# A change to a kernel

A Trainium2 kernel in raw Bass. Each change is traced through the code before it is run; then its result is given, and at the end why.

## The inputs

From the reference program:

~~~python
kernel_name = 'mk_decoder_preln_d1_seqx_r4_f9e012'
~~~

The reference program's inputs, by name, type and shape:

~~~text
x: float32 [1, 2048, 256]
ctx_1024: float32 [1, 1601, 256]
mask_BxSxS2_bf1: bool [1, 2048, 1601]
L0_attn_Wq: float32 [256, 256]
L0_attn_bq: float32 [256]
L0_attn_Wv: float32 [256, 256]
L0_attn_bv: float32 [256]
L0_attn_anomaly_matrix: float32 [256, 256]
L0_xattn_Wq: float32 [256, 256]
L0_xattn_Wkv: float32 [256, 512]
L0_xattn_Wo: float32 [256, 256]
L0_ffn_W1: float32 [4, 256, 1024]
L0_ffn_b1: float32 [4, 1024]
L0_ffn_W2: float32 [4, 1024, 256]
L0_ffn_b2: float32 [4, 256]
L0_ffn_Wg: float32 [256, 4]
L0_ffn_bg: float32 [4]
~~~

## The kernel

This version passes the check below. Parts that the changes do not touch are left out, as marked.

~~~python
from contextlib import ExitStack
import numpy as np
import concourse.bass as bass
from concourse import mybir
ALU = mybir.AluOpType
ACT = mybir.ActivationFunctionType
AX = mybir.AxisListType
F32 = mybir.dt.float32
F32R = mybir.dt.float32r
F16 = mybir.dt.float16
BF16 = mybir.dt.bfloat16
U8 = mybir.dt.uint8
I32 = mybir.dt.int32
U32 = mybir.dt.uint32
P = 128
N = 2048
D = 256
C = D // P
T = N // P
M = 1601
H = 4
HD = D // H
KB = 402
MP = 4 * KB
MC = -(-M // P)
MLAST = M - (MC - 1) * P
NB = N // 512
E = 4
DF = 1024
FC = DF // P
EPS = 1e-5
PAD_BIAS = -3.38e38
MAX_CAP = 3.0e38
MASKED = 3.4e38
REGION = N + P
SPARE = E * REGION
REC = D + 4
BLOCKS = T + E - 1
XROWS = SPARE + E * P
V_TOP = 4096.0
XHALF = 2 * 512
RING = 4
NOBODY = 65536.0
LOOP = False
DBG = False
def split_groups(h):
    return [range(g, min(g + 4, MC)) for g in range(0, MC, 4)]
XG = split_groups(0)
NG = len(XG)
STEPS = ([("x", 2, 2), ("x", 2, 3)] + [("x", 3, g) for g in range(4)] + [("s", g) for g in range(4)]
         + [("x", h, g) for h in (0, 1) for g in range(4)] + [("x", 2, 0), ("x", 2, 1)])
SMALL = {0: ("xn",), 1: ("xq",), 2: ("qs",), 8: ("o",), 10: ("wo",), 14: ("x3",), 16: ("gate",), 18: ("rank",)}
USES = [use for n, step in enumerate(STEPS) for use in ([step, SMALL[n]] if n in SMALL else [step])]
assert len(USES) % 2 == 0
def stage_of(use):
    if use[0] == "s":
        return 0
    if use[0] in ("xn", "xq", "qs") or (use[0] == "x" and (use[1] < 2 or use[1:] in ((2, 0), (2, 1)))):
        return 1
    return 2
def active(use, j):
    return 0 <= j - stage_of(use) < T
def previous_use(use, j):
    k = USES.index(use)
    bank = k % 2
    for back in range(3):
        order = USES[:k] if back == 0 else USES
        for at in range(len(order) - 1, -1, -1):
            if at % 2 == bank and active(USES[at], j - back):
                return USES[at], back
    return None, 0
def build(nc, io):
    with ExitStack() as ctx:
        emit(nc, io, ctx)
def emit(nc, io, ctx):
    def sb(name, shape, dt, on=None):
        return (on or ctx).enter_context(nc.sbuf_tensor(name, shape, dt))
    def sem(name):
        return ctx.enter_context(nc.semaphore(name))
    u_dram = nc.dram_tensor("u_dram", [T, P, 2 * C, P], F32, kind="Internal").ap()
    rows_dram = nc.dram_tensor("rows_dram", [XROWS, REC], F32, kind="Internal").ap()
    scores = ctx.enter_context(nc.psum_tensor("scores", [P, 4, 512], F32))
    flip = ctx.enter_context(nc.psum_tensor("flip", [P, 2, 512], F32))
    self_out = ctx.enter_context(nc.psum_tensor("self_out", [P, 512], F32))
    cross_out = ctx.enter_context(nc.psum_tensor("cross_out", [P, 512], F32))
    ident = sb("ident", [P, P], F32)
    barrier = sb("barrier", [P, 4], F32)
    below = sb("below", [P, P], BF16)
    ones = sb("ones", [P, P], BF16)
    minus_half = sb("minus_half", [P, T], F32)
    plus_half = sb("plus_half", [P, T], F32)
    token = sb("token", [P, 1], F32)
    expert_w = sb("expert_w", [P, E], F32)
    seen = sb("seen", [P, E], F32)
    norms = sb("norms", [P, T], F32)
    v_scale = sb("v_scale", [P, 2], F32)
    bg_row = sb("bg_row", [P, E], F32)
    wg = sb("wg", [P, C, E], F32)
    wq_cross = sb("wq_cross", [P, 2, C, D], F32R)
    wo_cross = sb("wo_cross", [P, 2, C, D], F32R)
    region_base = sb("region_base", [P, E], F32)
    lane = sb("lane", [P, 1], F32)
    sixteenth = sb("sixteenth", [P, E, T], F32)
    block_no = sb("block_no", [P, 2, BLOCKS], F32)
    ffn = ExitStack()
    w1s = sb("w1s", [P, 2, C, E * DF], F32R, ffn)
    w2s = sb("w2s", [P, 2, FC, E * D], F32R, ffn)
    w_stage = sb("w_stage", [P, 2, C * DF], F32, ffn)
    b1_row = sb("b1_row", [P, E * DF], F32, ffn)
    b2_row = sb("b2_row", [P, E * D], F32, ffn)
    rows = sb("rows", [P, RING, REC], F32, ffn)
    xn_f = sb("xn_f", [P, D], F32, ffn)
    xt_f = sb("xt_f", [P, 2, C, P], F32R, ffn)
    hidden = sb("hidden", [P, DF], F32, ffn)
    ht = sb("ht", [P, 2, FC, P], F32R, ffn)
    base_f = sb("base_f", [P, D], F32, ffn)
    out_f = sb("out_f", [P, 2, D], F32, ffn)
    who = sb("who", [P, RING, 1], U32, ffn)
    bs_f = sb("bs_f", [P, 6], F32, ffn)
    mv_f = sb("mv_f", [P, 2], F32, ffn)
# ... lines 121 to 129 left out
    ffn.close()
    keep = ctx.enter_context(ExitStack())
    keys_self = sb("keys_self", [P, 2, C, N], F32R, keep)
    vals_self = sb("vals_self", [P, T, 2, D], F32R, keep)
# ... lines 134 to 171 left out
    x1_old = sb("x1_old", [P, D], F32, loop)
    xn = sb("xn", [P, D], F32, loop)
    xt = sb("xt", [P, 2, C, P], F32R, loop)
    qs = sb("qs", [P, H, 2, HD], F32R, loop)
    qt = sb("qt", [P, H, P], F32R, loop)
    o_sum = sb("o_sum", [P, H, HD], F32, loop)
# ... lines 178 to 259 left out
    coef_step = sem("coef_step")
    x1_ready = sem("x1_ready")
    stats1 = sem("stats1")
    rstd1 = sem("rstd1")
# ... lines 264 to 310 left out
    s_pads = sem("s_pads")
    s_pad_ok = sem("s_pad_ok")
    s_dbg = sem("s_dbg")
    attention_done = sem("attention_done")
    pad_dest = sem("pad_dest")
    pad_dest_i = sem("pad_dest_i")
    pads_out = sem("pads_out")
    table_step = sem("table_step")
    table_ready = sem("table_ready")
    w_loaded = [sem("w_loaded_even"), sem("w_loaded_odd")]
    b_loaded = sem("b_loaded")
    w_hi = sem("w_hi")
    w_lo = sem("w_lo")
    rows_loaded = sem("rows_loaded")
    f_stats = sem("f_stats")
    f_mean = sem("f_mean")
    f_eps = sem("f_eps")
    f_rstd = sem("f_rstd")
    f_xn = sem("f_xn")
    f_who = sem("f_who")
    f_x_flipped = sem("f_x_flipped")
    f_xt_hi = sem("f_xt_hi")
    f_xt_lo = sem("f_xt_lo")
    f_h = sem("f_h")
    f_bias = sem("f_bias")
    f_gelu = sem("f_gelu")
    f_h_flipped = sem("f_h_flipped")
    f_ht_hi = sem("f_ht_hi")
    f_ht_lo = sem("f_ht_lo")
    f_y = sem("f_y")
    f_base = sem("f_base")
    f_out = sem("f_out")
    f_stored = sem("f_stored")
    done = {
        "s": lambda u, t: (s_lo, 4 * t + u[1] + 1),
        "x": lambda u, t: (x_lo, 16 * t + 4 * u[1] + u[2] + 1),
        "xn": lambda u, t: (xt_lo, t + 1),
        "xq": lambda u, t: (qs_lo, t + 1),
        "qs": lambda u, t: (qt_ready, t + 1),
        "o": lambda u, t: (ot_lo, t + 1),
        "wo": lambda u, t: (x2_ready, t + 1),
        "x3": lambda u, t: (x3t_ready, t + 1),
        "gate": lambda u, t: (logits_ready, t + 1),
        "rank": lambda u, t: (rank_used, t + 1),
    }
    def bank(use):
        return USES.index(use) % 2
    GROUPS = N // 512
    block = ctx.enter_context(nc.Block())
    def run_pipeline(eng, body):
        for j in (0, 1):
            body(j, j)
        if LOOP:
            with eng.Fori(2, T - 1) as j:
                body(j, 5)
        else:
            for j in range(2, T - 1):
                body(j, j)
        for j in (T - 1, T, T + 1):
            body(j, j)
    def run_blocks(eng, body):
        body(0, 0)
        if LOOP:
            with eng.Fori(1, BLOCKS - 1 - RING, RING) as b:
                for n in range(RING):
                    body(b + n, 1 + n + RING)
        else:
            for b in range(1, BLOCKS - 2):
                body(b, b)
        for b in (BLOCKS - 2, BLOCKS - 1, BLOCKS):
            body(b, b)
    @block.sync
    def _(sp):
        sp.dma_start(x_all[:, :, :], io["x"].rearrange("(t p) d -> p t d", p=P)).then_inc(s_x_in, 16)
        for n, w in enumerate(("WqT", "AT", "WvT")):
            sp.dma_start(w_raw[:, n, :, :], io[w].rearrange("(c p) n -> p c n", p=P)).then_inc(s_w0, 16)
        sp.dma_start(bq_col[:, :], io["bq"].rearrange("(c p) -> p c", p=P), allow_slow_non_contiguous=True).then_inc(s_w0, 16)
        sp.dma_start(bv_row[:, :], bass.AP(io["bv"].tensor, 0, [[0, P], [1, D]])).then_inc(s_w0, 16)
        sp.dma_start(bg_row[:, :], bass.AP(io["bg"].tensor, 0, [[0, P], [1, E]])).then_inc(s_w0, 16)
        sp.dma_start(wg[:, :, :], io["Wg"].rearrange("(c p) e -> p c e", p=P)).then_inc(s_w0, 16)
        for g in range(GROUPS):
            sp.wait_ge(s_ulo, C * (g + 1))
            sp.wait_ge(s_uhi, C * (g + 1))
# ... lines 394 to 408 left out
        def loads_a(t):
            sp.dma_start(u_tile[:, :, :].bitcast(F32), u_dram[bass.ds(t, 1), :, :, :].rearrange("a p c s -> p (a c) s")).then_inc(u_loaded, 16)
        def loads_x(t):
            sp.dma_start(x_tile[:, :], io["x"][bass.ds(t * P, P), :]).then_inc(x_loaded, 16)
        def loads_m(t):
            sp.dma_start(mask_tile[:, :], io["mask"][bass.ds(t * P, P), :]).then_inc(mask_loaded, 16)
# ... lines 415 to 417 left out
        def body(j, k):
            if 1 <= k <= T - 1:
                sp.wait_ge(bias_ready, j)
                loads_m(j)
            if k < T - 1:
                sp.wait_ge(scores_ready, 4 * j + 4)
                loads_a(j + 1)
                sp.wait_ge(x1_ready, j + 1)
                loads_x(j + 1)
        run_pipeline(sp, body)
        sp.wait_ge(attention_done, 3)
        sp.wait_ge(routed, 16 * T)
        for n in range(2 * E):
# ... lines 431 to 434 left out
            if n < E:
                sp.dma_start(w_stage[:, n % 2, :].rearrange("p (c n) -> p c n", c=C),
                             io["W1"][e].rearrange("(c p) n -> p c n", p=P)).then_inc(w_loaded[n % 2], 16)
            else:
                sp.dma_start(w_stage[:, n % 2, :].rearrange("p (c n) -> p c n", c=FC),
                             io["W2"][e].rearrange("(c p) n -> p c n", p=P)).then_inc(w_loaded[n % 2], 16)
# ... lines 441 to 446 left out
        def load_rows(b, k):
            if k >= 1:
                sp.wait_ge(rows_loaded, 16 * b)
            row = sp.value_load(table[0:1, 0, bass.ds(b, 1)], min_val=0, max_val=XROWS - P)
            sp.dma_start(rows[:, k % RING, :], rows_dram[bass.ds(row, P), :]).then_inc(rows_loaded, 16)
        for b in range(2):
            load_rows(b, b)
        def blocks(b, k):
            if k < BLOCKS - 2:
                if k >= 2:
                    sp.wait_ge(f_base, b - 1)
                    sp.wait_ge(f_who, b - 1)
                load_rows(b + 2, k + 2)
# ... lines 460 to 462 left out
    def _(pool):
# ... lines 464 to 507 left out
        def body(j, k):
# ... lines 509 to 515 left out
            if b:
                if c:
                    pool.wait_ge(record_filled, j - 1)
                pool.wait_ge(x1_ready, j)
                pool.wait_ge(s_pads, 4)
                pool.tensor_copy(x1_old[:, :], x1[:, :]).then_inc(x1_copied, 1)
# ... lines 522 to 554 left out
            def norm(b, k):
                pool.wait_ge(f_eps, b + 1)
                pool.tensor_tensor(rs_f[:, 1:2], rs_f[:, 0:1], minus_half[:, 0:1], ALU.pow).then_inc(f_rstd, 1)
                if k >= RING:
                    pool.wait_ge(f_stored, 16 * (b - RING + 1))
                pool.wait_ge(rows_loaded, 16 * (b + 1))
                pool.wait_ge(s_pads, 4)
                pool.tensor_copy(who[:, k % RING, :], rows[:, k % RING, D:D + 1]).then_inc(f_who, 1)
# ... lines 563 to 579 left out
    def _(pe):
        def three(out, lhs, rhs, first=True, last=True):
            n = 0
            for c in range(C):
                for a, b in ((0, 0), (0, 1), (1, 0)):
                    mm = pe.matmul(out, lhs(a, c), rhs(b, c), start=(n == 0 and first), stop=(n == 3 * C - 1 and last))
                    n += 1
            return mm
        pe.wait_ge(s_const, 15)
        NS = 3
        for g in range(GROUPS):
            for c in range(C):
# ... lines 592 to 594 left out
                for n in range(4):
                    tr = pe.transpose(flip[:, c, n * P:(n + 1) * P], x_all[:, 4 * g + n, c * P:(c + 1) * P], ident[:, :])
                tr.then_inc(s_ptf, 1)
            if g == 0:
                pe.wait_ge(s_wsplit_lo, NS)
            pe.wait_ge(s_ptlo, C * (g + 1))
            for o in range(C):
                if g:
                    pe.wait_ge(s_qlo, C * (g - 1) + o + 1)
                three(scores[:, o, :], lambda a, c: w_self[:, 0, a, c, o * P:(o + 1) * P],
                      lambda b, c: xt_pro[:, b, c, :]).then_inc(s_q, 1)
            for n in range(4):
                if g and n % 2 == 0:
                    pe.wait_ge(s_vt, 4 * (g - 1) + n + 2)
                three(scores[:, 2 + n // 2, (n % 2) * D:(n % 2 + 1) * D] , lambda a, c: xt_pro[:, a, c, n * P:(n + 1) * P],
                      lambda b, c: w_self[:, 2, b, c, :]).then_inc(s_v, 1)
            for o in range(C):
                pe.wait_ge(s_qlo, C * (g + 1))
                if g:
                    pe.wait_ge(s_ulo, C * (g - 1) + o + 1)
                out = self_out if o == 0 else cross_out
                three(out[:, :], lambda a, c: w_self[:, 1, a, c, o * P:(o + 1) * P],
                      lambda b, c: keys_self[:, b, c, g * 512:(g + 1) * 512]).then_inc(s_u, 1)
        pe.wait_ge(s_vt, 4 * GROUPS)
        n_k = 0
        for g in range(4):
            pe.wait_ge(s_w2lo, 4)
            pe.wait_ge(s_ctxlo, g + 1)
            for h in range(H):
                if g:
                    pe.wait_ge(s_klo, H * (g - 1) + h + 1)
                three(scores[:, h, 0:KB], lambda a, c: wk_dup[:, a, c, h, :, :],
                      lambda b, c: ctx_t[:, b, c, g * KB:(g + 1) * KB]).then_inc(s_k, 1)
        for m in range(MC):
            rows = P if m < MC - 1 else MLAST
            if m >= 2:
                pe.wait_ge(s_vxf, m - 1)
            three(flip[0:rows, m % 2, 0:D], lambda a, c: ctx_t[:, a, c, m * P:m * P + rows],
                  lambda b, c: wv_cross[:, b, c, :]).then_inc(s_vx, 1)
        pe.wait_ge(s_pro1, 6)
        def wait_bank(use, j, k):
            before, back = previous_use(use, k)
            if before is not None:
                s, v = done[before[0]](before, j - back - stage_of(before))
                pe.wait_ge(s, v)
        def self_scores(j, k, n):
            if n == 0:
                pe.wait_ge(u_loaded, 16 * (j + 1))
            if k >= 2:
                pe.wait_ge(xmax_a if n < 2 else xmax, 4 * (j - 1))
            elif k == 1:
                pe.wait_ge(self_exp, 1 + n // 2)
            three(scores[:, n, :], lambda a, c: u_tile[:, a * C + c, :],
                  lambda b, c: keys_self[:, b, c, n * 512:(n + 1) * 512]).then_inc(scores_ready, 1)
        def self_flip(j, k, g):
            use = ("s", g)
            if g % 2 == 0:
                pe.wait_ge(self_exp, 2 * j + g // 2 + 1)
            wait_bank(use, j, k)
            for n in range(4):
                m = 4 * g + n
                tr = pe.transpose(flip[:, bank(use), n * P:(n + 1) * P], exp_self[:, m * P:(m + 1) * P], ident[:, :])
            tr.then_inc(s_flipped, 1)
        def self_values(j, k, g):
            pe.wait_ge(s_lo, 4 * j + g + 1)
            if g == 0 and k >= 1:
                pe.wait_ge(x1_ready, j)
            for n in range(4):
                m = 4 * g + n
                for a, b in ((0, 0), (0, 1), (1, 0)):
                    mm = pe.matmul(self_out[:, 0:D], ps_self[:, g % 2, a, n * P:(n + 1) * P], vals_self[:, m, b, :],
                                   start=(m == 0 and a == 0 and b == 0), stop=(m == T - 1 and a == 1))
            mm.then_inc(s_used, 1)
        def cross_scores(j, k, h, half):
            if h == 0 and half == 0:
                pe.wait_ge(qt_ready, j)
            if h == 0 and k < T:
                pe.wait_ge(self_exp, 2 * j + half + 1)
            if h > 0 or k >= T:
                pe.wait_ge(xmax if half else xmax_a, 4 * (j - 1) + h)
            for n in (2 * half, 2 * half + 1):
                for part in range(2):
                    mm = pe.matmul(scores[:, n, 0:KB], qt[:, h, :], keys_cross[:, part, h, n * KB:(n + 1) * KB],
                                   start=(part == 0), stop=(part == 1))
            mm.then_inc(xs_ready, 1)
        def cross_flip(j, k, h, g):
            use = ("x", h, g)
            t = j - stage_of(use)
            if g % 2 == 0:
                pe.wait_ge(xexp, 8 * t + 2 * h + g // 2 + 1)
            wait_bank(use, j, k)
            for n, m in enumerate(XG[g]):
                rows = P if m < MC - 1 else MLAST
                tr = pe.transpose(flip[0:rows, bank(use), n * P:(n + 1) * P], exp_cross[:, h % 2, m * P:m * P + rows], ident[:, :])
            tr.then_inc(x_flipped, 1)
        def cross_values(j, k, h, g):
            t = j - (2 if (h, g) == STEPS[-1][1:] else stage_of(("x", h, g)))
            pe.wait_ge(x_lo, 16 * t + 4 * h + g + 1)
            if h == 0 and g == 0 and k >= 2:
                pe.wait_ge(o_summed, t)
            for n, m in enumerate(XG[g]):
                rows = P if m < MC - 1 else MLAST
                pe.matmul(cross_out[:, h * P:(h + 1) * P], ps_cross[0:rows, g % 2, 0, n * P:(n + 1) * P],
                          vals_cross[0:rows, m, h, :, :], start=(m == 0), stop=False, skip_group_check=True)
                mm = pe.matmul(cross_out[:, h * P:h * P + HD], ps_cross[0:rows, g % 2, 1, n * P:(n + 1) * P],
                               vals_cross[0:rows, m, h, 0, :], start=False, stop=(m == MC - 1), skip_group_check=True)
            mm.then_inc(x_used, 1)
        def small(use, j, k, ready, value, filled, work):
            pe.wait_ge(ready, value)
            wait_bank(use, j, k)
            work(flip[:, bank(use), :]).then_inc(filled, 1)
        def flip_row(src):
            def work(out):
                for c in range(C):
                    tr = pe.transpose(out[:, c * P:(c + 1) * P], src[:, c * P:(c + 1) * P], ident[:, :])
                return tr
            return work
        def flip_queries(out):
            for h in range(H):
                tr = pe.transpose(out[:, h * P:(h + 1) * P], qs[:, h, :, :].bitcast(F32), ident[:, :])
            return tr
        def gate(out):
            for c in range(C):
                mm = pe.matmul(out[:, 0:E], x3t[:, c, :], wg[:, c, :], start=(c == 0), stop=(c == C - 1))
            return mm
        def rank(out):
            pe.matmul(out[:, 0:E], below[:, :], onehot16[:, :], start=True, stop=True)
            return pe.matmul(out[:, E:2 * E], ones[:, :], onehot16[:, :], start=True, stop=True)
        def body(j, k):
            a, b, c = k < T, 1 <= k <= T, k >= 2
            if c:
                cross_flip(j, k, 2, 2)
            if b:
                small(("xn",), j, k, xn_ready, j, xn_flipped, flip_row(xn))
            if a:
                self_scores(j, k, 0)
# ... lines 731 to 733 left out
            if b:
                small(("xq",), j, k, xt_lo, j, q_ready,
                      lambda out: three(out[:, 0:D], lambda a, c: xt[:, a, c, :], lambda b, c: wq_cross[:, b, c, :]))
            if a:
                self_scores(j, k, 1)
# ... lines 739 to 741 left out
            if b:
                small(("qs",), j, k, qs_lo, j, q_flipped, flip_queries)
            if a:
                self_scores(j, k, 2)
# ... lines 746 to 782 left out
            if c:
                small(("wo",), j, k, ot_lo, j - 1, wo_ready,
                      lambda out: three(out[:, 0:D], lambda a, c: ot[:, a, c, :], lambda b, c: wo_cross[:, b, c, :]))
            if a:
                self_values(j, k, 3)
# ... lines 788 to 796 left out
            if c:
                small(("x3",), j, k, xn3_ready, j - 1, x3_flipped, flip_row(xn3))
            if b:
                cross_scores(j, k, 2, 1)
# ... lines 801 to 804 left out
            if c:
                small(("gate",), j, k, x3t_ready, j - 1, gate_ready, gate)
            if b:
                cross_scores(j, k, 3, 0)
# ... lines 809 to 813 left out
            if c:
                small(("rank",), j, k, onehot_ready, j - 1, rank_ready, rank)
            if b:
                cross_values(j, k, 1, 3)
# ... lines 818 to 822 left out
        def flip_x(b, k):
            pe.wait_ge(f_xn, b + 1)
            for c in range(C):
                tr = pe.transpose(self_out[:, c * P:(c + 1) * P], xn_f[:, c * P:(c + 1) * P], ident[:, :])
            tr.then_inc(f_x_flipped, 1)
        def blocks(b, k):
            if k == 0:
                flip_x(0, 0)
            if k >= 1:
                for n in range(2):
                    pe.wait_ge(f_gelu, 2 * (b - 1) + n + 1)
                    for c in range(4):
                        f = 4 * n + c
                        tr = pe.transpose(flip[:, n, c * P:(c + 1) * P], hidden[:, f * P:(f + 1) * P], ident[:, :])
                    tr.then_inc(f_h_flipped, 1)
            if k < BLOCKS:
# ... lines 839 to 842 left out
                for n in range(2):
                    three(scores[:, n, :], lambda a, c: xt_f[:, a, c, :],
                          lambda p, c: w1s[:, p, c, bass.ds(off + n * 512, 512)]).then_inc(f_h, 1)
            if k < BLOCKS - 1:
                flip_x(b + 1, k + 1)
            if k >= 1:
# ... lines 849 to 853 left out
                for f in range(FC):
                    if f % 4 == 0:
                        pe.wait_ge(f_ht_lo, 2 * (b - 1) + f // 4 + 1)
                    for a, p in ((0, 0), (0, 1), (1, 0)):
                        mm = pe.matmul(cross_out[:, 0:D], ht[:, a, f, :], w2s[:, p, f, bass.ds(off2, D)],
                                       start=(f == 0 and a == 0 and p == 0), stop=(f == FC - 1 and a == 1))
                mm.then_inc(f_y, 1)
        run_blocks(pe, blocks)
    @block.scalar
    def _(act):
        def copy(out, in_, **kw):
            return act.activation(out, in_, ACT.Copy, **kw)
        act.wait_ge(s_w0, 16 * 7)
        for n in range(3):
            copy(w_self[:, n, 0, :, :], w_raw[:, n, :, :]).then_inc(s_wsplit_hi, 1)
        for g in range(GROUPS):
            for c in range(C):
                act.wait_ge(s_ptf, C * g + c + 1)
                if g:
                    act.wait_ge(s_v, 4 * g)
                    act.wait_ge(s_q, C * g)
                copy(xt_pro[:, 0, c, :], flip[:, c, :]).then_inc(s_pthi, 1)
            for o in range(C):
                act.wait_ge(s_q, C * g + o + 1)
# ... lines 878 to 882 left out
            for o in range(C):
                act.wait_ge(s_u, C * g + o + 1)
                if g:
                    act.wait_ge(s_u_st, 16 * g)
                out = self_out if o == 0 else cross_out
                act.activation(u_out[:, :, o, :], out[:, :].rearrange("p (t s) -> p t s", t=4), ACT.Copy,
                               scale=1.0 / 16.0).then_inc(s_uhi, 1)
# ... lines 890 to 906 left out
        for m in range(MC):
            rows = P if m < MC - 1 else MLAST
            act.wait_ge(s_vx, m + 1)
            if m == MC - 1:
                act.wait_ge(s_vall, 1)
            copy(v_f32[0:rows, m, :], flip[0:rows, m % 2, 0:D]).then_inc(s_vxf, 1)
        act.wait_ge(s_vsc, 4)
        for m in range(MC):
# ... lines 915 to 920 left out
        def cross_hi(j, k, h, g):
            use = ("x", h, g)
            t = j - stage_of(use)
            act.wait_ge(x_flipped, 16 * t + 4 * h + g + 1)
            if h + g + k > 3 + 0:
                pass
            w = len(XG[g]) * P
            rows = P if g < NG - 1 else MLAST
            if not (k == 1 and h == 0 and g < 2):
                act.wait_ge(x_used, 16 * t + 4 * h + g - 1)
            copy(ps_cross[0:rows, g % 2, 0, 0:w], flip[0:rows, bank(use), 0:w]).then_inc(x_hi, 1)
        def self_hi(j, k, g):
            act.wait_ge(s_flipped, 4 * j + g + 1)
            if not (k == 0 and g < 2):
                act.wait_ge(s_used, 4 * j + g - 1)
            copy(ps_self[:, g % 2, 0, :], flip[:, bank(("s", g)), :]).then_inc(s_hi, 1)
        def body(j, k):
            a, b, c = k < T, 1 <= k <= T, k >= 2
            if c:
                cross_hi(j, k, 2, 2)
            if b:
                act.wait_ge(xn_flipped, j)
                copy(xt[:, 0, :, :], flip[:, bank(("xn",)), 0:D].rearrange("p (c s) -> p c s", c=C)).then_inc(xt_hi, 1)
            if c:
                cross_hi(j, k, 2, 3)
            if b:
                act.wait_ge(q_ready, j)
                if k >= 2:
                    act.wait_ge(q_flipped, j - 1)
                copy(qs[:, :, 0, :], flip[:, bank(("xq",)), 0:D].rearrange("p (h d) -> p h d", h=H)).then_inc(qs_hi, 1)
            if c:
                cross_hi(j, k, 3, 0)
            if b:
                act.wait_ge(q_flipped, j)
                if k >= 2:
                    act.wait_ge(xs_ready, 8 * (j - 1))
                act.activation(qt[:, :, :], flip[:, bank(("qs",)), :].rearrange("p (h s) -> p h s", h=H), ACT.Copy,
                               scale=HD ** -0.5).then_inc(qt_ready, 1)
            if c:
                cross_hi(j, k, 3, 1)
                cross_hi(j, k, 3, 2)
            if a:
                act.wait_ge(self_max, j + 1)
                if k >= 1:
                    act.wait_ge(s_used, 4 * j)
                    act.wait_ge(x1_ready, j)
                act.activation(exp_self[:, 0:N // 2].rearrange("p (n s) -> p n s", n=NB // 2), scores[:, 0:NB // 2, :], ACT.Exp,
                               bias=sneg[:, 0:1], accum_out=sden[:, 0:1]).then_inc(self_exp, 1)
# ... lines 969 to 977 left out
            if c:
                act.wait_ge(o_flipped, j - 1)
                copy(ot[:, 0, :, :], flip[:, bank(("o",)), 0:D].rearrange("p (c s) -> p c s", c=C)).then_inc(ot_hi, 1)
            if b:
                cross_exp(j, k, 0, 0)
# ... lines 983 to 993 left out
            if c:
                act.wait_ge(x3_flipped, j - 1)
                if k > 2:
                    act.wait_ge(gate_ready, j - 2)
                copy(x3t[:, :, :], flip[:, bank(("x3",)), 0:D].rearrange("p (c s) -> p c s", c=C)).then_inc(x3t_ready, 1)
            if b:
                cross_hi(j, k, 1, 1)
# ... lines 1001 to 1008 left out
        def cross_exp(j, k, h, half):
            if half == 0:
                act.wait_ge(xmax, 4 * (j - 1) + h + 1)
                if h == 0 and k >= 2:
                    act.wait_ge(o_step, 3 * (j - 1))
            cols = slice(XHALF, MP) if half else slice(0, XHALF)
            act.activation(exp_cross[:, h % 2, cols], exp_cross[:, h % 2, cols], ACT.Exp, bias=xneg[:, h % 2, 1:2],
                           scale=-1.0, accum_out=xden[:, half, h:h + 1]).then_inc(xexp, 1)
# ... lines 1017 to 1021 left out
        for n in range(2 * E):
            e = n % E
            act.wait_ge(w_loaded[n % 2], 16 * (n // 2 + 1))
            if n < E:
                copy(w1s[:, 0, :, e * DF:(e + 1) * DF], w_stage[:, n % 2, :].rearrange("p (c n) -> p c n", c=C)).then_inc(w_hi, 1)
            else:
                copy(w2s[:, 0, :, e * D:(e + 1) * D], w_stage[:, n % 2, :].rearrange("p (c n) -> p c n", c=FC)).then_inc(w_hi, 1)
        def blocks(b, k):
            def x_hi_f(b):
                act.wait_ge(f_x_flipped, b + 1)
                copy(xt_f[:, 0, :, :], self_out[:, 0:D].rearrange("p (c s) -> p c s", c=C)).then_inc(f_xt_hi, 1)
            def gelu(b, n):
                act.wait_ge(f_bias, 2 * b + n + 1)
                cols = slice(n * 512, (n + 1) * 512)
                act.activation(hidden[:, cols], hidden[:, cols], ACT.Gelu).then_inc(f_gelu, 1)
            if k == 0:
                x_hi_f(0)
            if k >= 1:
                for n in range(2):
                    act.wait_ge(f_h_flipped, 2 * (b - 1) + n + 1)
                    if k >= 2:
                        act.wait_ge(f_y, b - 1)
                    copy(ht[:, 0, 4 * n:4 * n + 4, :], flip[:, n, :].rearrange("p (c s) -> p c s", c=4)).then_inc(f_ht_hi, 1)
            if k < BLOCKS:
                gelu(b, 0)
# ... lines 1047 to 1052 left out
    def _(dve):
        def low(out, full, hi):
            return dve.tensor_tensor(out, full, hi, ALU.subtract)
        dve.wait_ge(s_x_in, 16)
        for t in range(T):
# ... lines 1058 to 1079 left out
        for g in range(GROUPS):
            for c in range(C):
                dve.wait_ge(s_pthi, C * g + c + 1)
                low(xt_pro[:, 1, c, :], flip[:, c, :], xt_pro[:, 0, c, :].bitcast(F32)).then_inc(s_ptlo, 1)
            for o in range(C):
                dve.wait_ge(s_qhi, C * g + o + 1)
# ... lines 1086 to 1102 left out
            for o in range(C):
                dve.wait_ge(s_uhi, C * g + o + 1)
                out = self_out if o == 0 else cross_out
                dve.scalar_tensor_tensor(out=u_out[:, :, C + o, :], in0=out[:, :].rearrange("p (t s) -> p t s", t=4),
                                         scalar=1.0 / 16.0, in1=u_out[:, :, o, :].bitcast(F32), op0=ALU.mult,
# ... lines 1108 to 1149 left out
        def cross_lo(j, k, h, g):
            use = ("x", h, g)
            t = j - stage_of(use)
            w = len(XG[g]) * P
            rows = P if g < NG - 1 else MLAST
            dve.wait_ge(x_hi, 16 * t + 4 * h + g + 1)
            low(ps_cross[0:rows, g % 2, 1, 0:w], flip[0:rows, bank(use), 0:w], ps_cross[0:rows, g % 2, 0, 0:w]).then_inc(x_lo, 1)
        def self_lo(j, k, g):
            dve.wait_ge(s_hi, 4 * j + g + 1)
            low(ps_self[:, g % 2, 1, :], flip[:, bank(("s", g)), :], ps_self[:, g % 2, 0, :].bitcast(F32)).then_inc(s_lo, 1)
        def part_max(j, k, n):
            dve.wait_ge(scores_ready, 4 * j + n + 1)
            dve.tensor_reduce(smax[:, n:n + 1], scores[:, n, :], AX.X, ALU.max).then_inc(max_part, 1)
        def cross_max(j, k, h, half):
            dve.wait_ge(xs_ready, 8 * (j - 1) + 2 * h + half + 1)
            if half == 0:
                if h == 0:
                    dve.wait_ge(bias_ready, j)
                if h >= 2 or k >= 2:
                    dve.wait_ge(x_flipped, 16 * (j - 1) + 4 * (h - 1))
            else:
                dve.wait_ge(xmax_a, 4 * (j - 1) + h + 1)
            cols = slice(2 * half * KB, 2 * (half + 1) * KB)
            dve.tensor_tensor_reduce(exp_cross[:, h % 2, cols].rearrange("p (n s) -> p n s", n=2),
                                     scores[:, 2 * half:2 * half + 2, 0:KB],
                                     mask_bias[:, cols].rearrange("p (n s) -> p n s", n=2), -1.0,
                                     xneg[:, h % 2, 0:1] if half else MAX_CAP, ALU.add, ALU.min,
                                     xneg[:, h % 2, half:half + 1]).then_inc(xmax if half else xmax_a, 1)
        def body(j, k):
            a, b, c = k < T, 1 <= k <= T, k >= 2
            if c:
                cross_lo(j, k, 2, 2)
            if b:
                dve.wait_ge(xt_hi, j)
                low(xt[:, 1, :, :], flip[:, bank(("xn",)), 0:D].rearrange("p (c s) -> p c s", c=C),
                    xt[:, 0, :, :].bitcast(F32)).then_inc(xt_lo, 1)
            if a:
# ... lines 1187 to 1189 left out
            if b:
                dve.wait_ge(qs_hi, j)
                low(qs[:, :, 1, :], flip[:, bank(("xq",)), 0:D].rearrange("p (h d) -> p h d", h=H),
                    qs[:, :, 0, :].bitcast(F32)).then_inc(qs_lo, 1)
            if a:
                part_max(j, k, 1)
# ... lines 1196 to 1232 left out
            if c:
                dve.wait_ge(ot_hi, j - 1)
                low(ot[:, 1, :, :], flip[:, bank(("o",)), 0:D].rearrange("p (c s) -> p c s", c=C),
                    ot[:, 0, :, :].bitcast(F32)).then_inc(ot_lo, 1)
            if b:
# ... lines 1238 to 1250 left out
            if c:
                dve.wait_ge(wo_ready, j - 1)
                dve.wait_ge(record_filled, j - 1)
                dve.tensor_tensor(record[:, 0:D], flip[:, bank(("wo",)), 0:D], record[:, 0:D], ALU.add).then_inc(x2_ready, 1)
            if a:
                dve.wait_ge(coef_step, 2 * j + 2)
# ... lines 1257 to 1260 left out
                dve.scalar_tensor_tensor(out=x1[:, :], in0=self_out[:, 0:D], scalar=scoef[:, 1:2], in1=x_tile[:, :],
                                         op0=ALU.mult, op1=ALU.add).then_inc(x1_ready, 1)
                dve.wait_ge(x1_ready, j + 1)
                dve.bn_stats(bs1[:, :], x1[:, :]).then_inc(stats1, 1)
            if c:
# ... lines 1266 to 1272 left out
            if a:
                dve.wait_ge(mean1, j + 1)
                dve.tensor_scalar(rs1[:, 0:1], mv1[:, 1:2], EPS, None, ALU.add).then_inc(stats1, 1)
            if c:
                dve.wait_ge(stats3, 2 * (j - 1) - 1)
                dve.bn_aggr(mv3[:, :], bs3[:, :]).then_inc(mean3, 1)
                dve.wait_ge(mean3, j - 1)
                dve.tensor_scalar(rs3[:, 0:1], mv3[:, 1:2], EPS, None, ALU.add).then_inc(stats3, 1)
            if b:
                cross_lo(j, k, 0, 2)
            if a:
                dve.wait_ge(rstd1, j + 1)
                dve.tensor_scalar(xn[:, :], x1[:, :], mv1[:, 0:1], rs1[:, 1:2], ALU.subtract, ALU.mult).then_inc(xn_ready, 1)
            if c:
                dve.wait_ge(rstd3, j - 1)
                dve.tensor_scalar(xn3[:, :], record[:, 0:D], mv3[:, 0:1], rs3[:, 1:2], ALU.subtract,
                                  ALU.mult).then_inc(xn3_ready, 1)
            if b:
                cross_lo(j, k, 0, 3)
                cross_max(j, k, 2, 0)
                cross_lo(j, k, 1, 0)
                cross_max(j, k, 2, 1)
                cross_lo(j, k, 1, 1)
                cross_lo(j, k, 1, 2)
            if c:
                gates(j, k, 0)
            if b:
                cross_lo(j, k, 1, 3)
            if c:
                gates(j, k, 1)
            if b:
                cross_max(j, k, 3, 0)
            if c:
                gates(j, k, 2)
            if b:
                cross_lo(j, k, 2, 0)
                cross_max(j, k, 3, 1)
                cross_lo(j, k, 2, 1)
            if c:
                ranks(j, k)
        def gates(j, k, part):
            def after(n):
                dve.wait_ge(gate_step, 6 * (j - 2) + n)
            if part == 0:
                dve.wait_ge(gate_ready, j - 1)
                dve.tensor_tensor(logits[:, :], flip[:, bank(("gate",)), 0:E], bg_row[:, :], ALU.add).then_inc(logits_ready, 1)
                dve.wait_ge(logits_ready, j - 1)
                dve.tensor_reduce(gsc[:, 0, 0:1], logits[:, :], AX.X, ALU.max).then_inc(gate_step, 1)
            elif part == 1:
                after(1)
                dve.scalar_tensor_tensor(out=gsc[:, 1, :], in0=logits[:, :], scalar=gsc[:, 0, 0:1], in1=expert_w[:, :],
                                         op0=ALU.is_equal, op1=ALU.mult).then_inc(gate_step, 1)
                after(2)
                dve.tensor_reduce(gsc[:, 2, 0:1], gsc[:, 1, :], AX.X, ALU.max).then_inc(gate_step, 1)
            else:
                after(3)
                dve.tensor_scalar(gsc[:, 3, 0:1], gsc[:, 2, 0:1], 0.0, float(E), ALU.is_equal, ALU.mult).then_inc(gate_step, 1)
                after(4)
                dve.tensor_tensor(gsc[:, 4, 0:1], gsc[:, 3, 0:1], gsc[:, 2, 0:1], ALU.add).then_inc(gate_step, 1)
                after(5)
                dve.tensor_scalar(onehot[:, :], expert_w[:, :], gsc[:, 4, 0:1], None, ALU.is_equal).then_inc(gate_step, 1)
                after(6)
                if k > 2:
                    dve.wait_ge(rank_ready, j - 2)
                dve.tensor_copy(onehot16[:, :], onehot[:, :]).then_inc(onehot_ready, 1)
        def ranks(j, k):
            dve.wait_ge(rank_ready, j - 1)
            dve.tensor_tensor(rank_e[:, :], flip[:, bank(("rank",)), 0:E], seen[:, :], ALU.add).then_inc(rank_added, 1)
            dve.wait_ge(rank_added, j - 1)
            dve.tensor_tensor(seen[:, :], flip[:, bank(("rank",)), E:2 * E], seen[:, :], ALU.add).then_inc(rank_used, 1)
            dve.tensor_tensor_reduce(gsc[:, 5, :], rank_e[:, :], onehot[:, :], 1.0, 0.0, ALU.mult, ALU.add,
                                     dest[:, 0:1]).then_inc(dest_step, 1)
            dve.wait_ge(dest_step, j - 1)
            if k > 2:
                dve.wait_ge(routed, 16 * (j - 2))
            dve.tensor_copy(dest_i[:, :], dest[:, :]).then_inc(dest_ready, 1)
        run_pipeline(dve, body)
        dve.wait_ge(s_pads, 4)
        dve.wait_ge(rank_used, T)
        dve.tensor_scalar(pad_f[:, 0:E], seen[:, :], lane[:, 0:1], None, ALU.add).then_inc(pad_dest, 1)
        dve.wait_ge(pad_dest, 1)
        dve.tensor_copy(pad_i[:, 0:E], pad_f[:, 0:E]).then_inc(pad_dest_i, 1)
        dve.wait_ge(pad_dest_i, 1)
        dve.wait_ge(pads_out, 16 * E)
        dve.tensor_copy(barrier[:, 1:2], ident[:, 0:1]).then_inc(attention_done, 2)
        dve.wait_ge(attention_done, 3)
        steps = [0]
        def step(op):
            steps[0] += 1
            op.then_inc(table_step, 1)
            dve.wait_ge(table_step, steps[0])
        step(dve.tensor_tensor(count[:, :], seen[:, :], region_base[:, :], ALU.subtract))
        step(dve.tensor_tensor(over[:, :, :], count[:, :].unsqueeze(2).broadcast_to([P, E, T]), sixteenth[:, :, :], ALU.is_gt))
        step(dve.tensor_reduce(need[:, :], over[:, :, :], AX.X, ALU.add))
        step(dve.tensor_copy(ends[:, 0:1], need[:, 0:1]))
        for e in range(1, E):
            step(dve.tensor_tensor(ends[:, e:e + 1], ends[:, e - 1:e], need[:, e:e + 1], ALU.add))
        step(dve.tensor_tensor(past[:, :, :], block_no[:, 0, :].unsqueeze(2).broadcast_to([P, BLOCKS, E]),
                               ends[:, :].unsqueeze(1).broadcast_to([P, BLOCKS, E]), ALU.is_ge))
        step(dve.tensor_reduce(tab[:, 0, :], past[:, :, :], AX.X, ALU.add))
        step(dve.tensor_tensor(past_n[:, :, :], past[:, :, :], need[:, :].unsqueeze(1).broadcast_to([P, BLOCKS, E]), ALU.mult))
        step(dve.tensor_reduce(tab[:, 1, :], past_n[:, :, :], AX.X, ALU.add))
        step(dve.scalar_tensor_tensor(out=tab[:, 2, :], in0=tab[:, 0, :], scalar=float(REGION), in1=block_no[:, 1, :],
                                      op0=ALU.mult, op1=ALU.add))
        step(dve.scalar_tensor_tensor(out=tab[:, 3, :], in0=tab[:, 1, :], scalar=-float(P), in1=tab[:, 2, :],
                                      op0=ALU.mult, op1=ALU.add))
        dve.tensor_copy(table[:, 0, :], tab[:, 3, :]).then_inc(table_ready, 1)
        step(dve.tensor_scalar(tab[:, 4, :], tab[:, 0, :], float(E - 1), float(DF), ALU.min, ALU.mult))
        dve.tensor_copy(table[:, 1, :], tab[:, 4, :]).then_inc(table_ready, 1)
        dve.wait_ge(table_ready, 2)
        step(dve.tensor_scalar(tab[:, 4, :], tab[:, 0, :], float(E - 1), float(D), ALU.min, ALU.mult))
        dve.tensor_copy(table[:, 2, :], tab[:, 4, :]).then_inc(table_ready, 1)
        dve.wait_ge(table_ready, 3)
        def split_lo(n):
            e = n % E
            dve.wait_ge(w_hi, n + 1)
            if n < E:
                w, cols, ch = w1s, slice(e * DF, (e + 1) * DF), C
            else:
                w, cols, ch = w2s, slice(e * D, (e + 1) * D), FC
            low(w[:, 1, :, cols], w_stage[:, n % 2, :].rearrange("p (c n) -> p c n", c=ch),
                w[:, 0, :, cols].bitcast(F32)).then_inc(w_lo, 1)
# ... lines 1395 to 1410 left out
        def normalise(b, k):
            dve.wait_ge(f_rstd, b + 1)
            if k >= 1:
                dve.wait_ge(f_x_flipped, b)
            dve.tensor_scalar(xn_f[:, :], rows[:, k % RING, 0:D], mv_f[:, 0:1], rs_f[:, 1:2], ALU.subtract,
                              ALU.mult).then_inc(f_xn, 1)
        def blocks(b, k):
            def x_lo_f(b):
                dve.wait_ge(f_xt_hi, b + 1)
                low(xt_f[:, 1, :, :], self_out[:, 0:D].rearrange("p (c s) -> p c s", c=C),
                    xt_f[:, 0, :, :].bitcast(F32)).then_inc(f_xt_lo, 1)
# ... lines 1422 to 1427 left out
            if k >= 1:
                for n in range(2):
                    dve.wait_ge(f_ht_hi, 2 * (b - 1) + n + 1)
                    low(ht[:, 1, 4 * n:4 * n + 4, :], flip[:, n, :].rearrange("p (c s) -> p c s", c=4),
                        ht[:, 0, 4 * n:4 * n + 4, :].bitcast(F32)).then_inc(f_ht_lo, 1)
            if k < BLOCKS - 2:
# ... lines 1434 to 1458 left out
def kernel(**inputs):
# ... lines 1460 to 1463 left out
    def array(name):
        return _np.asarray(inputs[name])
    laid_out = {
        "x": array("x")[0],
# ... lines 1468 to 1486 left out
    for name, a in laid_out.items():
        arrays[name] = _np.ascontiguousarray(a)
        io[name] = nc.dram_tensor(name, arrays[name].shape, _mybir.dt.from_np(arrays[name].dtype), kind="ExternalInput").ap()
    io["out"] = nc.dram_tensor("out", (N, D), F32, kind="ExternalOutput").ap()
    build(nc, io)
    r = _run(nc, [arrays], core_ids=[0])
    return r.results[0]["out"].reshape(1, N, D)
~~~

## The check

Each version is built for the chip and then run in the instruction-level simulator with its race detector on. The run must end, and the outputs must be finite and agree with the reference within bounds. A version can fail by a data race, a semaphore race, a deadlock, NaN or inf, wrong values, a read of memory that it has not written, or a refusal by the build. The simulator fills memory that was never written with NaN and refuses most reads of bytes that still belong to an earlier tile.

## Change 1, to the kernel above

~~~diff
--- before.py
+++ after.py
@@ -47,13 +47,14 @@
     return [range(g, min(g + 4, MC)) for g in range(0, MC, 4)]
 XG = split_groups(0)
 NG = len(XG)
-STEPS = ([("x", 2, 2), ("x", 2, 3)] + [("x", 3, g) for g in range(4)] + [("s", g) for g in range(4)]
-         + [("x", h, g) for h in (0, 1) for g in range(4)] + [("x", 2, 0), ("x", 2, 1)])
-SMALL = {0: ("xn",), 1: ("xq",), 2: ("qs",), 8: ("o",), 10: ("wo",), 14: ("x3",), 16: ("gate",), 18: ("rank",)}
-USES = [use for n, step in enumerate(STEPS) for use in ([step, SMALL[n]] if n in SMALL else [step])]
-assert len(USES) % 2 == 0
+BANKS = {("x", 2, 2): 0, ("xn",): 1, ("x", 2, 3): 2, ("xq",): 0, ("x", 3, 0): 1, ("qs",): 2, ("x", 3, 1): 0,
+         ("x", 3, 2): 1, ("x", 3, 3): 2, ("s", 0): 0, ("s", 1): 1, ("sum",): 2, ("s", 2): 0, ("o",): 1,
+         ("s", 3): 0, ("x", 0, 0): 1, ("wo",): 0, ("x", 0, 1): 1, ("x", 0, 2): 2, ("x", 0, 3): 0,
+         ("x", 1, 0): 1, ("x3",): 2, ("x", 1, 1): 0, ("x", 1, 2): 1, ("gate",): 2, ("x", 1, 3): 0,
+         ("x", 2, 0): 1, ("rank",): 2, ("x", 2, 1): 2}
+USES = list(BANKS)
 def stage_of(use):
-    if use[0] == "s":
+    if use[0] in ("s", "sum"):
         return 0
     if use[0] in ("xn", "xq", "qs") or (use[0] == "x" and (use[1] < 2 or use[1:] in ((2, 0), (2, 1)))):
         return 1
@@ -62,11 +63,10 @@
     return 0 <= j - stage_of(use) < T
 def previous_use(use, j):
     k = USES.index(use)
-    bank = k % 2
     for back in range(3):
         order = USES[:k] if back == 0 else USES
         for at in range(len(order) - 1, -1, -1):
-            if at % 2 == bank and active(USES[at], j - back):
+            if BANKS[USES[at]] == BANKS[use] and active(USES[at], j - back):
                 return USES[at], back
     return None, 0
 def build(nc, io):
@@ -80,8 +80,8 @@
     u_dram = nc.dram_tensor("u_dram", [T, P, 2 * C, P], F32, kind="Internal").ap()
     rows_dram = nc.dram_tensor("rows_dram", [XROWS, REC], F32, kind="Internal").ap()
     scores = ctx.enter_context(nc.psum_tensor("scores", [P, 4, 512], F32))
-    flip = ctx.enter_context(nc.psum_tensor("flip", [P, 2, 512], F32))
-    self_out = ctx.enter_context(nc.psum_tensor("self_out", [P, 512], F32))
+    flip = ctx.enter_context(nc.psum_tensor("flip", [P, 3, 512], F32))
+    self_out = flip[:, 2, :]
     cross_out = ctx.enter_context(nc.psum_tensor("cross_out", [P, 512], F32))
     ident = sb("ident", [P, P], F32)
     barrier = sb("barrier", [P, 4], F32)
@@ -344,6 +344,7 @@
     done = {
         "s": lambda u, t: (s_lo, 4 * t + u[1] + 1),
         "x": lambda u, t: (x_lo, 16 * t + 4 * u[1] + u[2] + 1),
+        "sum": lambda u, t: (x1_ready, t + 1),
         "xn": lambda u, t: (xt_lo, t + 1),
         "xq": lambda u, t: (qs_lo, t + 1),
         "qs": lambda u, t: (qt_ready, t + 1),
@@ -354,7 +355,7 @@
         "rank": lambda u, t: (rank_used, t + 1),
     }
     def bank(use):
-        return USES.index(use) % 2
+        return BANKS[use]
     GROUPS = N // 512
     block = ctx.enter_context(nc.Block())
     def run_pipeline(eng, body):
@@ -657,8 +658,8 @@
             tr.then_inc(s_flipped, 1)
         def self_values(j, k, g):
             pe.wait_ge(s_lo, 4 * j + g + 1)
-            if g == 0 and k >= 1:
-                pe.wait_ge(x1_ready, j)
+            if g == 0:
+                wait_bank(("sum",), j, k)
             for n in range(4):
                 m = 4 * g + n
                 for a, b in ((0, 0), (0, 1), (1, 0)):
@@ -688,7 +689,7 @@
                 tr = pe.transpose(flip[0:rows, bank(use), n * P:(n + 1) * P], exp_cross[:, h % 2, m * P:m * P + rows], ident[:, :])
             tr.then_inc(x_flipped, 1)
         def cross_values(j, k, h, g):
-            t = j - (2 if (h, g) == STEPS[-1][1:] else stage_of(("x", h, g)))
+            t = j - (2 if (h, g) == (2, 1) else stage_of(("x", h, g)))
             pe.wait_ge(x_lo, 16 * t + 4 * h + g + 1)
             if h == 0 and g == 0 and k >= 2:
                 pe.wait_ge(o_summed, t)
@@ -1306,10 +1307,13 @@
                 gates(j, k, 2)
             if b:
                 cross_lo(j, k, 2, 0)
+            if c:
+                ranks(j, k)
+            if b:
                 cross_max(j, k, 3, 1)
                 cross_lo(j, k, 2, 1)
             if c:
-                ranks(j, k)
+                destination(j, k)
         def gates(j, k, part):
             def after(n):
                 dve.wait_ge(gate_step, 6 * (j - 2) + n)
@@ -1340,6 +1344,7 @@
             dve.tensor_tensor(rank_e[:, :], flip[:, bank(("rank",)), 0:E], seen[:, :], ALU.add).then_inc(rank_added, 1)
             dve.wait_ge(rank_added, j - 1)
             dve.tensor_tensor(seen[:, :], flip[:, bank(("rank",)), E:2 * E], seen[:, :], ALU.add).then_inc(rank_used, 1)
+        def destination(j, k):
             dve.tensor_tensor_reduce(gsc[:, 5, :], rank_e[:, :], onehot[:, :], 1.0, 0.0, ALU.mult, ALU.add,
                                      dest[:, 0:1]).then_inc(dest_step, 1)
             dve.wait_ge(dest_step, j - 1)
~~~

### Trace

1. The hunks, in order.
 - `STEPS`, `SMALL` and the parity `assert` give way to a `BANKS` dict over three flip banks. `USES` becomes its key order, with a new use `("sum",)` after `("s", 1)`.
 - `stage_of` gives `sum` stage 0.
 - `previous_use` compares `BANKS` values instead of `at % 2`.
 - `flip` grows from 2 to 3 banks, and `self_out` becomes the view `flip[:, 2, :]`.
 - `done` gains `"sum"`: `x1_ready`, value t+1. `bank` returns `BANKS[use]`.
 - `self_values` at g=0 replaces `pe.wait_ge(x1_ready, j)` by `wait_bank(("sum",), j, k)`.
 - `cross_values` names (2, 1) in place of `STEPS[-1][1:]`.
 - On DVE, `ranks` moves ahead of `cross_max(j, k, 3, 1)`, and its tail becomes `destination`, called last.

2. Space and operands. Previously scores took 4 banks, flip 2, self_out 1 and cross_out 1, which is 8. Now it is 4 + 3 + 1 = 8, the count the Trainium skill's PSUM page gives. `flip[:, 2, :]` is a [128, 512] view of one 2 KiB bank. Slicing a view again is already done by `flip_row`, which receives `flip[:, bank(use), :]` and takes `out[:, c * P:...]`. The value (2, 1) is exactly the old `STEPS[-1][1:]`, so t = j - 2 is kept.

3. Trip k=0. Active uses are s0 to s3 and sum. s0 and s1 find no earlier use and so wait for none; the old s0 and s1 likewise did. s2 (bank 0) waits for s0: `s_lo` 1. s3 is now bank 0 as well and waits for s2: `s_lo` 3. Could that lock? The s2 low part needs `self_hi(2)`, which waits `s_used` 1, from `self_values(0)`. The printed places show values lagging flips by one step: `self_values(3)` follows the step that carries `wo`, and `cross_values(1, 3)` follows that of `rank`. So `self_values(0)` precedes the s3 flip, and the wait can be met. For sum at k=0 nothing is found; the old code had `k >= 1` there, so the prologue handover of those bytes still rests on `pe.wait_ge(s_pro1, 6)`, whose incrementers are left out and untouched.

4. Trip k=1. xn (bank 1) waits for s1: `s_lo` 2. xq (bank 0) waits for s3: `s_lo` 4. qs (bank 2) waits for the sum of trip 0: `x1_ready` 1. sum of trip 1 waits for qs: `qt_ready` 1. The removed direct wait `x1_ready >= 1` is therefore carried by the qs wait earlier on PE. x02 (bank 2) waits for sum: `x1_ready` 2. With x3, gate and rank inactive, x21 waits for x02: `x_lo` 3.

5. A middle trip, j=5, bank 2 chain.
 - x23 (t=3) waits for x21 of trip 4: `x_lo` 16*3+10 = 58.
 - qs (t=4) waits for x23: 16*3+12 = 60.
 - x33 waits for qs: `qt_ready` 5.
 - sum (t=5) waits for x33: `x_lo` 64.
 - x02 (t=4) waits for sum: `x1_ready` 6.
 - x3 waits for x02: `x_lo` 67.
 - gate waits for x3: `x3t_ready` 4.
 - rank waits for gate: `logits_ready` 4.
 - x21 waits for rank: `rank_used` 4.
 Each counter fires on the use's final reader. `x_lo` follows `x_hi`, so both ACT and DVE have finished; `rank_used` follows the wait on `rank_added`, so both rank reads are over.

6. Banks 0 and 1 at j=5. Bank 0: x22 waits x13, xq waits x22, x31 waits xq, s0 waits x31, s2 waits s0, s3 waits s2, wo waits s3, x03 waits wo, x11 waits x03, x13 waits x11. Bank 1: xn waits x20, x30 waits xn, x32 waits x30, s1 waits x32, o waits s1, x00 waits o, x01 waits x00, x10 waits x01, x12 waits x10, x20 waits x12. No bank is rewritten before its reader's counter, so the PSUM page's bank collision between a new PE write and an earlier reader is excluded.

7. Does anything enter bank 2 while the sum accumulates over `self_values(0..3)`? Uses listed between sum and x02 are s2, o, s3, x00, wo, x01, in banks 0 and 1 only. By the lag, `self_values(0)` follows the s1 flip and `self_values(3)` follows wo, before step 12, which is x02. The exact placement of the x02 flip is in lines 788 to 796, left out; the one-step lag printed on both sides fits it. A `start=True` in another bank clears bits only in its own 2 KiB bank.

8. Could the new wait at x02 for `x1_ready` j+1 lock PE? x1 needs all four self sums, already issued. On DVE it comes right after `x2_ready`, which needs `wo_ready`, also earlier on PE. `coef_step` 2j+2 belongs to the self softmax; the x tile was requested by SP in body j-1. Lines 1257 to 1260 are left out. From k=2 on, old x02 already waited for `x2_ready` through wo's bank, so there only the short stretch to x1 is newly in the loop, and no printed line in it waits for PE work after x02.

9. Other newly stronger waits. x12 now needs x10's low part, which DVE does after `cross_max(2, 0)`; that needs `cross_scores(2, 0)`, ahead of the printed (2, 1) at step 14, and the x03 flip. x13 needs x11's low part, after `cross_max(2, 1)`, whose scores PE issues at step 14. x20 needs x12's low part, whose `cross_hi` waits on the x10 values, issued at step 15. All precede the waiting flip.

10. The moved `ranks`. x21 flips only after `rank_used` j-1. Left in its old place, `ranks` would have followed `cross_lo(2, 1)`, which needs the x21 flip. Now DVE does `cross_lo(2, 0)`, then `ranks`, then `cross_lo(2, 1)`. `rank_ready` j-1 comes from PE directly after x20; it needs `onehot_ready`, from `gates` part 2, printed earlier. No cycle follows.

11. `destination` reads `rank_e` and `onehot`. `rank_e` was completed by `dve.wait_ge(rank_added, j - 1)`, and `onehot` by `after(6)`. Neither is rewritten until the next body, after `dve.wait_ge(dest_step, j - 1)`. `dest_ready` keeps its place after `cross_lo(2, 1)`, so Pool sees the same order. `seen`, written in body j, is read again in body j+1 after a path through `rank_used`, PE and the flips.

12. Last trips. At k=16 sum is inactive, `self_values` is not called, and x02 falls back to x33 (t=14): `x_lo` 240. At k=17 qs is inactive, so x33 waits for x23; gate finds x3, and rank finds gate. Afterwards `flip_x` writes bank 2 only after `f_xn`, which lies behind `attention_done` and `rank_used` T. The FFN uses `flip[:, n, :]` for n of 0 and 1, disjoint from bank 2.

13. Weighing. No fault was met. The riskiest new access is the x02 transpose into bank 2, over the sum that DVE still has to read; `"sum": lambda u, t: (x1_ready, t + 1)` closes it through `wait_bank`. The remaining doubt is in the left-out body lines on which the lag and x1's waits rest. The forecast is a pass.

Verdict before the run: it passes the check (chance of passing: 88 in 100).

### Result

The version passed the check.

## Why change 1 passed

A near version deadlocked:

~~~text
DeadlockException: Deadlock detected!
simulate(): machine quiescent with 41 timeline(s) still parked — deadlock:
  core 0 I-106: parked on SemWait { wait: SyncWait { sync_type: semaphore, id: 174, ant_name: Some("bias_ready"), wait_mode: sem_ge_imm, wait_value: Some(3), wait_reg: None }, receive_overhead_ns: 0 }
  core 0 I-12301: parked on SemWait { wait: SyncWait { sync_type: semaphore, id: 179, ant_name: Some("x_flipped"), wait_mode: sem_ge_imm, wait_value: Some(26), wait_reg: None }, receive_overhead_ns: 4 }
[cut]
~~~

From that version to this one:

~~~diff
--- before.py
+++ after.py
@@ -1308,8 +1308,11 @@
             if b:
                 cross_lo(j, k, 2, 0)
+            if c:
+                ranks(j, k)
+            if b:
                 cross_max(j, k, 3, 1)
                 cross_lo(j, k, 2, 1)
             if c:
-                ranks(j, k)
+                destination(j, k)
         def gates(j, k, part):
             def after(n):
@@ -1342,4 +1345,5 @@
             dve.wait_ge(rank_added, j - 1)
             dve.tensor_tensor(seen[:, :], flip[:, bank(("rank",)), E:2 * E], seen[:, :], ALU.add).then_inc(rank_used, 1)
+        def destination(j, k):
             dve.tensor_tensor_reduce(gsc[:, 5, :], rank_e[:, :], onehot[:, :], 1.0, 0.0, ALU.mult, ALU.add,
                                      dest[:, 0:1]).then_inc(dest_step, 1)
~~~

The riskiest place is the DVE order near the end of `body`. In `BANKS`, `("rank",)` and `("x", 2, 1)` both sit in bank 2 and are adjacent in `USES`, so once rank is active `wait_bank` makes PE wait for `rank_used` before the `("x", 2, 1)` flip. DVE raises `rank_used` inside `ranks`. The flip in turn leads through `x_flipped` and `x_hi` to `cross_lo(j, k, 2, 1)`. So `ranks(j, k)` must precede that call in DVE's in-order program, and the new `if c: ranks(j, k)` directly after `cross_lo(j, k, 2, 0)` does this. `destination` reads no PSUM and can stay last.

The near version called `ranks` after `cross_lo(j, k, 2, 1)`. Its message shows a wait for `x_flipped` 26. By `16 * t + 4 * h + g + 1` that is t=1, h=2, g=1, ACT's `cross_hi` for (2, 1) in body 2, the first trip with rank active; there the PE flip needs `rank_used` 1. The ring PE, ACT, DVE follows from the code; the printed part of the message names neither the PE nor the DVE wait. SP's wait for `bias_ready` 3 is likely a consequence. In trip 1 rank is inactive, so no ring forms there.

The trace in hindsight. The forecast was right. Step 10 decided it: it says the old place would have had `ranks` follow `cross_lo(2, 1)`, "which needs the x21 flip", and the near version's deadlock is that ring. The bank chains and values recount correctly: 58, 60, 64 and 67 at j=5, `x_lo` 3 at k=1, 240 at k=16. Step 9 is false in part: it lists x13 among the newly stronger waits, but by the old parity x13 waited for x12's low part, which DVE does after x11's, so the new wait is weaker. The x20 wait is stronger only at k=1, since from k=2 on the old one was for `logits_ready`, which DVE raises after x12's low part. Its conclusion that these waits do not lock is unaffected. Step 13 named the x02 transpose over the sum as riskiest, though the near failure lay at x21. Steps 3, 7, 8 and 9 rested partly on left-out body lines for the lag, the x1 waits and some score issues; the pass settles those doubts for the simulator, not the chip.

To carry over. When PSUM uses are reassigned to banks, list each use's new predecessor in its bank, and check that every engine's program order raises the predecessor's release before that engine waits on anything derived from the successor, from the first trip in which both are active.
